# Modulated state-space mixer with a routed two-expert feed-forward layer

A Trainium2 kernel in raw Bass, and a series of changes to it. Each change is traced through the code, then its result is given.

For each of four batches the kernel normalizes and modulates the input, runs a convolution and a state-space scan, adds the residual, and routes every token to one of two experts. Pool scatters the modulated rows by expert into `rows_dram`, and sync loads them back as nine tiles of 256 rows into `sorted_rows`. Tensor transposes each tile into `xP`, scalar rounds it into `XShi`, and vector puts the remainder into `XSlo`. Eight hidden blocks then run `fc` and `proj` on tensor, the activation on scalar and vector, and accumulation on vector, with weights split the same way by scalar and pool. Buffers of the two phases share SBUF addresses, and counting semaphores such as `s_x2`, `s_sc1`, `s_xt` and `s_xhi` order all engines.

## The inputs

The reference program's inputs, by name, type and shape:

~~~text
L0_attn_x: float32 [4, 512, 512]
L0_attn_Wxproj: float32 [257, 512]
L0_attn_Winproj: float32 [128, 512]
L0_attn_Woutproj: float32 [512, 128]
L0_attn_conv_w: float32 [512, 1, 4]
L0_attn_conv_b: float32 [512]
L0_attn_A_log: float32 [128]
L0_attn_D: float32 [512]
L0_ffn_w_router: float32 [2, 512]
L0_ffn_w_fc: float32 [2, 2048, 512]
L0_ffn_w_proj: float32 [2, 512, 2048]
L0_c: float32 [4, 512]
L0_wmod: float32 [512, 3072]
~~~

## The kernel

This version passes the check below. Parts that the changes do not touch are left out, as marked.

~~~python
import concourse.bass as bass
from concourse import mybir
import numpy as np
from contextlib import ExitStack
F32 = mybir.dt.float32
F32R = mybir.dt.float32r
I32 = mybir.dt.int32
U32 = mybir.dt.uint32
ALU = mybir.AluOpType
ACT = mybir.ActivationFunctionType
P = 128
NB = 4
L = 512
DM = 512
S = 128
TAPS = 4
PAD = TAPS - 1
HID = 2048
NE = 2
TOK = NB * L
KT = DM // P
TJ = L // P
TILE = 256
SUB = TILE // P
NT = TOK // TILE + 1
ROWS = NT * TILE
HB = 256
NHB = HID // HB
HM = HB // P
CH = 8
ROW = DM + 8
XRING = 3
RING = 4
MODW = 3 * DM + 8
EPS = 1e-5
NO_TOKEN = 2 * TOK - 1
class Steps:
    def __init__(self, eng, sem):
        self.eng, self.sem, self.n = eng, sem, 0
    def mark(self, ins):
        ins.then_inc(self.sem, 1)
        self.n += 1
        return self.n
    def settle(self):
        self.eng.wait_ge(self.sem, self.n)
    def link(self, ins):
        self.mark(ins)
        self.settle()
def wait(eng, sem, count):
    if isinstance(count, int) and count <= 0:
        return
    eng.wait_ge(sem, count)
def build(nc, x, cT, wmod, wx, win, wout, conv_w, conv_b, A_log, Dvec, w_router, wffn, out):
    with ExitStack() as ctx:
        base = (nc.sbuf_base + 63) // 64 * 64
        def at(name, shape, dt, offset):
            return nc.alloc_sbuf_tensor_at(name, shape, dt, offset=base + offset)
        def sem(name):
            return ctx.enter_context(nc.semaphore(name))
        def psum(name):
            return ctx.enter_context(nc.psum_tensor(name, [P, 512], F32))
        CHB = CH * 512 * 4
# ... lines 63 to 65 left out
        XSB = KT * ROWS * 4
        o_acc = o_xs + 2 * XSB
        AB = HM * TILE * 4
# ... lines 69 to 84 left out
        res = at("res", [P, 2, TJ, ROW], F32, o_whi + CHB)
        z = at("z", [P, TJ, DM], F32, o_wlo + CHB)
        h2 = at("h2", [P, TJ, DM], F32, o_wlo + CHB + TJ * DM * 4)
        cur = [o_xs]
        def take(name, shape, dt=F32):
            o = cur[0]
            cur[0] += (int(np.prod(shape[1:])) * 4 + 31) // 32 * 32
            assert cur[0] <= o_const, cur[0] - o_const
            return at(name, shape, dt, o)
        o_bc = cur[0]
        bc = take("bc", [P, NB, MODW])
        x_in = take("x_in", [P, XRING, TJ, DM])
        u = take("u", [P, L])
        w1 = take("w1", [P, L])
        lw = take("lw", [P, L])
        delta = take("delta", [P, L])
        dA = take("dA", [P, L])
        o_wr = cur[0]
        Bu = take("Bu", [P, L])
        hs = take("hs", [P, L])
        hT = take("hT", [P, KT, L + PAD])
        o_xc = cur[0]
        xc = take("xc", [P, 2, KT, L])
        diag = take("diag", [P, NB, KT, P])
        woutg = take("woutg", [P, NB, DM])
        wx_sb = take("wx_sb", [P, KT, 2 * S + 1])
        wdb = take("wdb", [P, KT, P])
        win_sb = take("win_sb", [P, KT, S])
        wout_sb = take("wout_sb", [P, DM])
        junk = take("junk", [P, DM])
        slots = [o_bc, o_bc + KT * 2048, o_bc + 2 * KT * 2048, o_whi, o_whi + KT * 2048, o_wlo]
        wm = [at(f"wm{n}", [P, KT, 512], F32, o) for n, o in enumerate(slots)]
        wr = at("wr", [P, NE, DM], F32, o_wr)
        ga_bc = at("ga_bc", [P, NB, DM], F32, o_wlo + CHB + TJ * DM * 4)
        modrow = at("modrow", [NB, 4, DM], F32, o_raw)
# ... lines 120 to 122 left out
        def const(name, shape, dt=F32):
            o = cur[0]
            cur[0] += (int(np.prod(shape[1:])) * 4 + 31) // 32 * 32
            assert cur[0] <= top, cur[0] - top
            return at(name, shape, dt, o)
# ... lines 128 to 167 left out
        rank = const("rank", [P, TJ])
        pos = const("pos", [P, TJ])
        run = const("run", [P, 1])
        posI = const("posI", [P, TJ], I32)
        tokbat = const("tokbat", [P, NB * TJ, 2], I32)
        tokF = const("tokF", [P, NB * TJ])
        back = const("back", [P, NB * TJ])
        n0f = const("n0f", [P, 1])
        n0I = const("n0I", [P, 1], I32)
        gapf = const("gapf", [P, SUB])
        gapI = const("gapI", [P, SUB], I32)
        bank = [psum(f"bank{i}") for i in range(8)]
        pT = bank[0:2]
        pB, pC, pD, pX = bank[2:6]
        pR = bank[6:8]
        hP = bank[0:2]
        yP = bank[2:4]
        xP = bank[4:6]
        ga_dram = nc.dram_tensor("ga_rows", [NB, DM], F32, kind="Internal").ap()
        gb_dram = nc.dram_tensor("gb_rows", [NB, DM], F32, kind="Internal").ap()
        mod_dram = nc.dram_tensor("mod_rows", [NB, MODW], F32, kind="Internal").ap()
        rows_dram = nc.dram_tensor("sorted_tokens", [ROWS, DM], F32, kind="Internal").ap()
        res_dram = nc.dram_tensor("sorted_residuals", [ROWS, ROW], F32, kind="Internal").ap()
# ... lines 191 to 257 left out
        s_ea = sem("margin_exp_ready")
        s_tw = sem("top_weight_ready")
        s_pad = sem("residual_padding_ready")
        s_m1 = sem("expert_mask_ready")
        s_pf = sem("prefix_counts_done")
        s_rk = sem("ranks_ready")
        s_pos = sem("positions_ready")
        s_tid = sem("token_numbers_ready")
        s_n0 = sem("count_ready")
        s_dve = sem("dve_steps")
        s_xt = sem("sorted_transposed")
        s_xhi = sem("sorted_hi_ready")
        s_xlo = sem("sorted_lo_ready")
        s_whi = sem("weights_hi_ready")
        s_wlo = sem("weights_lo_ready")
        s_h = [sem(f"h_done{m}") for m in range(HM)]
        s_relu = [sem(f"relu_ready{m}") for m in range(HM)]
        s_q = [sem(f"twice_h_ready{m}") for m in range(HM)]
        s_ah = [sem(f"a_hi_ready{m}") for m in range(HM)]
# ... lines 277 to 280 left out
        s_yu = [sem(f"y_used{s}") for s in range(SUB)]
        s_fin = sem("final_steps")
        s_or = [sem(f"out_row_ready{s}") for s in range(SUB)]
        EARLY = {1: (0, 1, 2), 2: (3, 4, 5), 3: (6, 7)}
        DVE_H2 = (2, 3)
        def h2_by_pool(b):
            return [j for j in range(TJ) if not (b == NB - 1 and j in DVE_H2)]
        def z2_by_act(b):
            return [j for j in range(TJ) if not (b == NB - 1 and j in DVE_H2)]
        def out_bank(b, j):
            return pT[j % 2] if b == NB - 1 and j >= 2 else pR[j % 2]
        block = ctx.enter_context(nc.Block())
        @block.sync
        def _(sp):
            def load_wmod(n, row):
                sp.dma_start(wm[n][:, :, :], wmod[row]).then_inc(s_wm[n], 16)
            def load_x(b):
                wait(sp, s_x2, TJ * (b - XRING + 1))
                sp.dma_start(x_in[:, b % XRING], x[b]).then_inc(s_x[b], 16)
            sp.dma_start(c_sb[:, :], cT).then_inc(s_c, 16)
            load_wmod(0, 1)
            load_x(0)
            load_wmod(1, 0)
            for dst, src in ((cw[:, :, :], conv_w), (cb[:, :], conv_b), (Dv[:, :], Dvec), (Al[:, :], A_log)):
                sp.dma_start(dst, src).then_inc(s_small, 16)
            load_wmod(2, 2)
            for dst, src in ((wx_sb[:, :, :], wx), (win_sb[:, :, :], win), (wout_sb[:, :], wout)):
                sp.dma_start(dst, src).then_inc(s_wt, 16)
            load_x(1)
            load_wmod(3, 4)
            sp.dma_start(wr[:, :, :].rearrange("p e d -> p (e d)"),
                         w_router.rearrange("e d -> (e d)").partition_broadcast(P)).then_inc(s_wr, 16)
            load_x(2)
            load_wmod(4, 3)
            load_wmod(5, 5)
            sp.wait_ge(s_mr, 3)
            sp.dma_start(ga_dram, modrow[:, 2, :]).then_inc(s_md, 16)
            sp.wait_ge(s_md, 16)
            for b in range(NB):
                sp.dma_start(ga_bc[:, b, :], ga_dram[b].partition_broadcast(P)).then_inc(s_gbc, 16)
            load_x(3)
            sp.wait_ge(s_mr, 5)
            sp.dma_start(mod_dram, packed[:, :]).then_inc(s_md, 16)
            sp.wait_ge(s_md, 32)
            for b in range(NB):
                sp.dma_start(bc[:, b, :], mod_dram[b].partition_broadcast(P)).then_inc(s_bc[b], 16)
            sp.wait_ge(s_mr, 6)
            sp.dma_start(gb_dram, modrow[:, 3, :]).then_inc(s_md, 16)
            sp.wait_ge(s_md, 48)
            for i in range(2):
                sp.dma_start(raw[:, 4 * i:4 * i + 4], wffn[0][:, 4 * i:4 * i + 4]).then_inc(s_raw[i], 16)
            for i in range(2):
                sp.wait_ge(s_whi, 4 * i + 4)
                sp.wait_ge(s_wlo, 4 * i + 4)
                sp.dma_start(raw[:, 4 * i:4 * i + 4], wffn[1, :, 4 * i:4 * i + 4]).then_inc(s_raw[i], 16)
            sp.wait_ge(s_sc1, 16 * (NB * TJ + SUB))
            sp.wait_ge(s_x2, TJ * NB)
            for t in range(NT):
                sp.dma_start(sorted_rows[:, SUB * t:SUB * t + SUB],
                             rows_dram[TILE * t:TILE * t + TILE].rearrange("(s p) d -> p s d", p=P)).then_inc(s_xs[t], 16)
            with sp.Fori(2, NHB) as hb:
                for i in range(2):
                    sp.wait_ge(s_whi, CH * (hb - 1) + 4 * i + 4)
                    sp.wait_ge(s_wlo, CH * (hb - 1) + 4 * i + 4)
                    sp.dma_start(raw[:, 4 * i:4 * i + 4], wffn[hb, :, 4 * i:4 * i + 4]).then_inc(s_raw[i], 16)
            sp.wait_ge(s_whi, CH * NHB)
            sp.wait_ge(s_wlo, CH * NHB)
            sp.wait_ge(s_sc2, 16 * (NB * TJ + SUB))
            sp.wait_ge(s_yy[SUB - 1], NT * (NHB - 1))
            for t in range(NT):
                for s in range(SUB):
                    wait(sp, s_out[t % RING][s], 16 * (t // RING))
                    sp.dma_start(res_row[t % RING][s][:, :], res_dram[TILE * t + P * s:TILE * t + P * s + P, :]).then_inc(s_rr[t % RING][s], 16)
        @block.gpsimd
        def _(pool):
# ... lines 356 to 370 left out
            for b in range(NB):
                pool.tensor_tensor(woutg[:, b, :], wout_sb[:, :], ga_bc[:, b, :], ALU.mult).then_inc(s_wg, 1)
            pool.memset(res[:, :, :, DM:ROW], 0.0).then_inc(s_pad, 1)
            pool.wait_ge(s_pad, 1)
            def low(hb, c):
                pool.wait_ge(s_whi, CH * hb + c + 1)
                pool.tensor_tensor(Wlo[:, hb % 2, c, :], raw[:, c, :], Whi[:, hb % 2, c, :].bitcast(F32),
                                   ALU.subtract).then_inc(s_wlo, 1)
            for b in range(NB):
                wait(pool, s_sc2, 16 * TJ * (b - 1))
                pool.tensor_copy(res[:, b % 2, :, DM + 1:DM + 3].bitcast(I32), tokbat[:, TJ * b:TJ * b + TJ, :]).then_inc(s_tid, 1)
                for c in EARLY.get(b, ()):
                    low(0, c)
                pool.wait_ge(s_bc[b], 16)
                for n, j in enumerate(h2_by_pool(b)):
                    pool.wait_ge(s_lg, TJ * b + j + 1)
                    pool.tensor_tensor(h2[:, j, :], h2[:, j, :], bc[:, b, 0:DM], ALU.mult).then_inc(s_h2m, 1)
                    pool.wait_ge(s_h2m, TJ * b + n + 1)
                    pool.tensor_tensor(h2[:, j, :], h2[:, j, :], bc[:, b, DM:2 * DM], ALU.add).then_inc(s_h2, 1)
                pool.wait_ge(s_pos, b + 1)
                pool.wait_ge(s_h2, TJ * b + len(h2_by_pool(b)))
                for j in range(TJ):
                    if b == NB - 1 and j in DVE_H2:
                        pool.wait_ge(s_h2d, DVE_H2.index(j) + 1)
                    pool.indirect_dma_start(out=rows_dram, out_offset=bass.IndirectOffsetOnAxis(ap=posI[:, j:j + 1], axis=0),
                                            in_=h2[:, j, :], in_offset=None).then_inc(s_sc1, 16)
                if b == NB - 1:
                    pool.wait_ge(s_n0, 2)
                    for g in range(SUB):
                        pool.indirect_dma_start(out=rows_dram, out_offset=bass.IndirectOffsetOnAxis(ap=gapI[:, g:g + 1], axis=0),
                                                in_=gap[:, 0:DM], in_offset=None).then_inc(s_sc1, 16)
                pool.wait_ge(s_tw, b + 1)
                pool.wait_ge(s_tid, b + 1)
# ... lines 404 to 406 left out
            for g in range(SUB):
                pool.indirect_dma_start(out=res_dram, out_offset=bass.IndirectOffsetOnAxis(ap=gapI[:, g:g + 1], axis=0),
                                        in_=gap[:, :], in_offset=None).then_inc(s_sc2, 16)
            pool.wait_ge(s_sc1, 16 * (NB * TJ + SUB))
            with pool.Fori(1, NHB) as hb:
                with pool.Fori(0, CH) as c:
# ... lines 413 to 436 left out
        def _(act):
# ... lines 438 to 457 left out
            def normalize1(b):
                act.wait_ge(s_rs, b + 1)
                wait(act, s_zT, KT * b)
                for j in range(TJ):
                    act.activation(z[:, j, :], x_in[:, b % XRING, j, :], ACT.Identity, bias=nm[:, j:j + 1],
                                   scale=rs[:, j:j + 1]).then_inc(s_z, 1)
# ... lines 464 to 477 left out
            def exp_minus_abs(b):
                act.wait_ge(s_pd, b + 1)
                wait(act, s_dl, b)
                act.activation(u[:, :], pD[:, :], ACT.Abs).then_inc(s_ab, 1)
                act.wait_ge(s_ab, b + 1)
                act.activation(u[:, :], u[:, :], ACT.Exp, scale=-1.0).then_inc(s_u, 1)
            def log_part(b):
                act.wait_ge(s_w1, b + 1)
                act.activation(lw[:, :], w1[:, :], ACT.Ln).then_inc(s_lw, 1)
            def decay(b):
                act.wait_ge(s_dl, b + 1)
                wait(act, s_hm, b)
                act.activation(dA[:, :], delta[:, :], ACT.Exp, scale=Acol[:, 0:1]).then_inc(s_dA, 1)
            def guess2(b):
                act.wait_ge(s_ve2, b + 1)
                act.activation(lnv2[:, :], ve2[:, :], ACT.Ln).then_inc(s_l2, 1)
                act.wait_ge(s_l2, b + 1)
                act.activation(r02[:, :], lnv2[:, :], ACT.Exp, scale=-0.5).then_inc(s_r2, 1)
            def normalize2(b):
                act.wait_ge(s_rs2, b + 1)
                wait(act, s_sc1, 16 * TJ * b)
                for j in z2_by_act(b):
                    act.activation(h2[:, j, :], res[:, b % 2, j, 0:DM], ACT.Identity, bias=nm2[:, j:j + 1],
                                   scale=rs2[:, j:j + 1]).then_inc(s_z2, 1)
            def margin_exp(b):
                act.wait_ge(s_al, b + 1)
                act.activation(eal[:, :], al[:, :], ACT.Exp, scale=-1.0).then_inc(s_ea, 1)
            def diagonals(b):
                for k in range(KT):
                    act.activation(diag[:, b, k, :], ident[:, :], ACT.Identity, scale=Dga[:, k, b:b + 1]).then_inc(s_diag, 1)
            def split(hb, c):
                act.activation(Whi[:, hb % 2, c, :], raw[:, c, :], ACT.Copy).then_inc(s_whi, 1)
            act.preload_act_table_set("natural_log_exp_and_others")
# ... lines 511 to 529 left out
            for b in range(NB):
# ... lines 531 to 535 left out
                for c in EARLY.get(b, ()):
                    act.wait_ge(s_raw[c // 4], 16)
                    split(0, c)
                if b + 1 < NB:
# ... lines 540 to 549 left out
                if b + 2 < NB:
                    modulate1(b + 2)
                else:
                    margin_exp(b)
            def high_rows(t):
                for s in range(SUB * t, SUB * t + SUB):
                    act.wait_ge(s_xt, s + 1)
                    act.activation(XShi[:, :, P * s:P * s + P], xP[s % 2][:, :].rearrange("p (k t) -> p k t", k=KT),
                                   ACT.Copy).then_inc(s_xhi, 1)
            def job(hb, t):
                i = NT * hb + t
                for m in range(HM):
                    act.wait_ge(s_h[m], i + 1)
                    wait(act, s_q[m], i)
                    act.activation(relu_h[:, m, :], hP[m][:, 0:TILE], ACT.Relu).then_inc(s_relu[m], 1)
                for m in range(HM):
                    act.wait_ge(s_q[m], i + 1)
                    wait(act, s_au[m], i)
                    act.activation(ahi[:, m, :], twice_h[:, m, :], ACT.Square, scale=0.5).then_inc(s_ah[m], 1)
                    wait(act, s_al2[m], i)
                    act.activation(a_full[:, m, :], twice_h[:, m, :], ACT.Square, scale=0.5).then_inc(s_af[m], 1)
            high_rows(0)
            for t in range(NT):
                if t + 1 < NT:
                    high_rows(t + 1)
                job(0, t)
                if t == 1:
                    act.wait_ge(s_sc2, 16 * (NB * TJ + SUB))
                if t > 0:
                    act.wait_ge(s_raw[(t - 1) // 4], 32)
                    split(1, t - 1)
            with act.Fori(1, NHB - 1) as hb:
                job(hb, 0)
                act.wait_ge(s_yy[SUB - 1], NT * hb)
                for i in range(2):
                    with act.Fori(4 * i, 4 * i + 4) as c:
                        job(hb, c + 1)
                        act.wait_ge(s_raw[i], 16 * (hb + 2))
                        split(hb + 1, c)
            with act.Fori(0, NT) as t:
                job(NHB - 1, t)
        @block.tensor
        def _(pe):
            def mod_row(r):
                wait(pe, s_mr, r - 1)
                if r >= 4:
                    pe.wait_ge(s_x2, r - 1)
                pe.wait_ge(s_wm[r], 16)
                for k in range(KT):
                    mm = pe.matmul(pR[r % 2][0:NB, :], sc[:, NB * k:NB * k + NB], wm[r][:, k, :],
                                   start=(k == 0), stop=(k == KT - 1))
                mm.then_inc(s_mm, 1)
            def mod_columns(rows):
                for n in rows:
                    for k in range(KT):
                        o = NB * (KT * n + k)
                        mm = pe.transpose(pX[:, o:o + NB], modrow[0:NB, n, P * k:P * k + P], ident[0:NB, 0:NB])
                mm.then_inc(s_mc, 1)
            def transposes1(b, ks=range(KT)):
                for k in ks:
                    wait(pe, s_hT, KT * b + k - 1)
                    for j in range(TJ):
                        if k == 0:
                            pe.wait_ge(s_z, TJ * b + j + 1)
                        mm = pe.transpose(pT[k % 2][:, P * j:P * j + P], z[:, j, P * k:P * k + P], ident[:, :])
                    mm.then_inc(s_zT, 1)
            def delta_product(b):
                wait(pe, s_dl, b)
                for k in range(KT):
                    pe.wait_ge(s_hT, KT * b + k + 1)
                    mm = pe.matmul(pD[:, :], wdb[:, k, :], hT[:, k, PAD:PAD + L], start=(k == 0), stop=(k == KT - 1))
                mm.then_inc(s_pd, 1)
            def B_C_products(b):
                wait(pe, s_hm, b)
                for n, bk in enumerate((pB, pC)):
                    for k in range(KT):
                        mm = pe.matmul(bk[:, :], wx_sb[:, k, S * n:S * n + S], hT[:, k, PAD:PAD + L],
                                       start=(k == 0), stop=(k == KT - 1))
                    mm.then_inc(s_pb, 1)
            def state_product(b):
                for k in range(KT):
                    pe.wait_ge(s_cv, KT * b + k + 1)
                    mm = pe.matmul(pX[:, :], win_sb[:, k, :], xc[:, b % 2, k, :], start=(k == 0), stop=(k == KT - 1))
                mm.then_inc(s_px, 1)
            def mixer_output(b):
                if b == 0:
                    pe.wait_ge(s_mr, 4)
                pe.wait_ge(s_hm, b + 1)
                pe.wait_ge(s_wg, b + 1)
                pe.wait_ge(s_diag, KT * (b + 1))
                for j in range(TJ):
                    if j < 2:
                        wait(pe, s_rk, b)
                    elif b < NB - 1:
                        pe.wait_ge(s_x2, TJ * b + j - 1)
                    else:
                        pe.wait_ge(s_hT, KT * NB)
                    bank_j = out_bank(b, j)
                    tokens = slice(P * j, P * j + P)
                    pe.matmul(bank_j[:, :], hs[:, tokens], woutg[:, b, :], start=True, stop=False)
                    for m in range(KT):
                        mm = pe.matmul(bank_j[:, P * m:P * m + P], xc[:, b % 2, m, tokens], diag[:, b, m, :],
                                       start=False, stop=(m == KT - 1))
                    mm.then_inc(s_y, 1)
            def prefix(b):
                if b == 0:
                    pe.wait_ge(s_g5, 1)
                pe.wait_ge(s_m1, b + 1)
                pe.wait_ge(s_x2, TJ * (b + 1))
                pe.matmul(pR[0][:, 0:TJ], before[:, :], m1[:, :], start=True, stop=True).then_inc(s_pf, 1)
                pe.matmul(pR[1][:, 0:TJ], ones[:, :], m1[:, :], start=True, stop=True).then_inc(s_pf, 1)
            pe.wait_ge(s_silu, 1)
            mod_row(0)
            mod_row(1)
            pe.wait_ge(s_const, 8)
            pe.wait_ge(s_mr, 2)
            mod_columns((0, 1))
            mod_row(2)
            transposes1(0)
            pe.wait_ge(s_wdb, 1)
            delta_product(0)
            B_C_products(0)
            pe.wait_ge(s_mr, 3)
            pe.wait_ge(s_cols, 1)
            mod_columns((2,))
            mod_row(3)
            pe.wait_ge(s_cols, 2)
            state_product(0)
            transposes1(1)
            for b in range(NB):
                mixer_output(b)
                if b + 1 < NB:
                    delta_product(b + 1)
                if b == 0:
                    mod_row(4)
                    mod_row(5)
                if b + 1 < NB:
                    B_C_products(b + 1)
                    state_product(b + 1)
                if b + 2 < NB:
                    transposes1(b + 2, (0, 1))
                prefix(b)
                if b + 2 < NB:
                    transposes1(b + 2, (2, 3))
            def transpose_rows(t):
                for s in range(SUB * t, SUB * t + SUB):
                    pe.wait_ge(s_xs[t], 16)
                    wait(pe, s_xhi, s - 1)
                    wait(pe, s_xlo, s - 1)
                    for k in range(KT):
                        mm = pe.transpose(xP[s % 2][:, P * k:P * k + P], sorted_rows[:, s, P * k:P * k + P], ident[:, :])
                    mm.then_inc(s_xt, 1)
            PARTS = ((0, 0), (0, 1), (1, 0))
            W, XS, A = (Whi, Wlo), (XShi, XSlo), (ahi, alo)
            def fc(par, hb, t):
                i = NT * hb + t
                def body(e):
                    for m in range(HM):
                        n = 0
                        for k in range(KT):
                            for wp, xp in PARTS:
                                o = HB * (k % 2) + P * m
                                mm = pe.matmul(hP[m][:, 0:TILE], W[wp][:, par, 2 * e + k // 2, o:o + P],
                                               XS[xp][:, k, bass.ds(t * TILE, TILE)],
                                               start=(n == 0), stop=(n == 3 * KT - 1))
                                n += 1
                        mm.then_inc(s_h[m], 1)
                for m in range(HM):
                    wait(pe, s_q[m], i)
                with pe.If(n0 > t * TILE):
                    body(0)
                with pe.Else():
                    body(1)
            def proj(par, hb, t):
                i = NT * hb + t
                def body(e, subs):
                    for m in range(HM):
                        for s in range(SUB):
                            if s not in subs:
                                if m == HM - 1:
                                    pe.matmul(yP[s][:, :], ahi[:, m, P * s:P * s + P], Whi[:, par, 4 + 2 * e + m, :],
                                              start=True, stop=True).then_inc(s_yy[s], 1)
                                continue
                            for n, (ap, wp) in enumerate(PARTS):
                                mm = pe.matmul(yP[s][:, :], A[ap][:, m, P * s:P * s + P], W[wp][:, par, 4 + 2 * e + m, :],
                                               start=(m == 0 and n == 0), stop=(m == HM - 1 and n == 2))
                            if m == HM - 1:
                                mm.then_inc(s_yy[s], 1)
                        if m < HM - 1:
                            mm.then_inc(s_au[m], 1)
                for m in range(HM):
                    pe.wait_ge(s_al2[m], i + 1)
                for s in range(SUB):
                    wait(pe, s_yu[s], i)
                with pe.If(n0 > t * TILE):
                    with pe.If(n0 > t * TILE + P):
                        body(0, (0, 1))
                    with pe.Else():
                        body(0, (0,))
                with pe.Else():
                    with pe.If(n0 > t * TILE - P):
                        body(1, (1,))
                    with pe.Else():
                        body(1, (0, 1))
            def fc_weights_ready(hb):
                pe.wait_ge(s_whi, CH * hb + CH // 2)
                pe.wait_ge(s_wlo, CH * hb + CH // 2)
            def proj_weights_ready(hb):
                pe.wait_ge(s_whi, CH * (hb + 1))
                pe.wait_ge(s_wlo, CH * (hb + 1))
            def rest_of_block(par, hb, last=False):
                fc(par, hb, 1)
                proj_weights_ready(hb)
                proj(par, hb, 0)
                with pe.Fori(2, NT) as t:
                    fc(par, hb, t)
                    proj(par, hb, t - 1)
                if not last:
                    fc_weights_ready(hb + 1)
                    fc(1 - par, hb + 1, 0)
                proj(par, hb, NT - 1)
            pe.wait_ge(s_rk, NB)
            transpose_rows(0)
            pe.wait_ge(s_n0, 2)
            n0 = pe.value_load(n0I[0:1, 0:1], min_val=0, max_val=TOK)
            fc_weights_ready(0)
            proj_weights_ready(0)
            for t in range(NT):
                if t + 1 < NT:
                    transpose_rows(t + 1)
                pe.wait_ge(s_xhi, SUB * (t + 1))
                pe.wait_ge(s_xlo, SUB * (t + 1))
                fc(0, 0, t)
                if t > 0:
                    proj(0, 0, t - 1)
            fc_weights_ready(1)
            fc(1, 1, 0)
            proj(0, 0, NT - 1)
            with pe.Fori(0, NHB // 2 - 1) as pair:
                rest_of_block(1, 2 * pair + 1)
                rest_of_block(0, 2 * pair + 2)
            rest_of_block(1, NHB - 1, last=True)
        @block.vector
        def _(dve):
# ... lines 794 to 805 left out
            def newton1_steps(b):
                def first():
                    dve.wait_ge(s_r0, b + 1)
                    wait(dve, s_z, TJ * b)
                    own.mark(dve.tensor_tensor(tt[:, :], r0[:, :], r0[:, :], ALU.mult))
                    dve.wait_ge(s_sumsq, TJ * (b - 1))
                    own.link(dve.tensor_scalar(ve[:, :], sumsq[:, :], 1.0 / DM, EPS, ALU.mult, ALU.add))
                def second():
                    own.mark(dve.tensor_tensor(tt[:, :], tt[:, :], ve[:, :], ALU.mult))
                def third():
                    own.settle()
                    own.mark(dve.tensor_scalar(tt[:, :], tt[:, :], -0.5, 1.5, ALU.mult, ALU.add))
                def fourth():
                    own.settle()
                    own.link(dve.tensor_tensor(rs[:, :], r0[:, :], tt[:, :], ALU.mult))
                    dve.tensor_tensor(nm[:, :], nmean[:, :], rs[:, :], ALU.mult).then_inc(s_rs, 1)
                return first, second, third, fourth
            def newton(vet, guess, tmp, rst, mvt, nmt, ready):
                own.link(dve.tensor_tensor(tmp[:, :], guess[:, :], guess[:, :], ALU.mult))
                own.link(dve.tensor_tensor(tmp[:, :], tmp[:, :], vet[:, :], ALU.mult))
                own.link(dve.tensor_scalar(tmp[:, :], tmp[:, :], -0.5, 1.5, ALU.mult, ALU.add))
                own.link(dve.tensor_tensor(rst[:, :], guess[:, :], tmp[:, :], ALU.mult))
                dve.scalar_tensor_tensor(nmt[:, :], mvt[:, :, 0], -1.0, rst[:, :], ALU.mult, ALU.mult).then_inc(ready, 1)
            def stats1(b):
                dve.wait_ge(s_x[b], 16)
                wait(dve, s_rs, b)
                stats(lambda j: x_in[:, b % XRING, j, :], st, mv, ve, s_zz)
            def newton1(b):
                dve.wait_ge(s_r0, b + 1)
                dve.wait_ge(s_zz, b + 1)
                wait(dve, s_z, TJ * b)
                newton(ve, r0, tt, rs, mv, nm, s_rs)
# ... lines 838 to 849 left out
            def softplus_residue(b):
                dve.wait_ge(s_u, b + 1)
                wait(dve, s_lw, b)
                dve.tensor_scalar(w1[:, :], u[:, :], 1.0, None, ALU.add).then_inc(s_w1, 1)
                dve.wait_ge(s_w1, b + 1)
                own.link(dve.scalar_tensor_tensor(u[:, :], w1[:, :], -1.0, u[:, :], ALU.add, ALU.subtract))
            def softplus(b):
                dve.wait_ge(s_lw, b + 1)
                own.link(dve.tensor_tensor(lw[:, :], lw[:, :], u[:, :], ALU.subtract))
                wait(dve, s_dA, b)
                dve.scalar_tensor_tensor(delta[:, :], pD[:, :], 0.0, lw[:, :], ALU.max, ALU.add).then_inc(s_dl, 1)
            def scan(b):
                p = b - 1
                dve.wait_ge(s_dl, b + 1)
                dve.wait_ge(s_pb, 2 * b + 1)
                own.mark(dve.tensor_tensor(Bu[:, :], delta[:, :], pB[:, :], ALU.mult))
# ... lines 866 to 868 left out
                dve.wait_ge(s_px, b + 1)
                dve.tensor_tensor(Bu[:, :], Bu[:, :], pX[:, :], ALU.mult).then_inc(s_bu, 1)
                if p >= 0:
                    counts(p)
                dve.wait_ge(s_bu, b + 1)
                dve.wait_ge(s_dA, b + 1)
                wait(dve, s_y, TJ * b)
                own.mark(dve.tensor_tensor_scan(hs[:, :], dA[:, :], Bu[:, :], 0.0, ALU.mult, ALU.add))
                if p >= 0:
                    ranks(p)
                own.settle()
                dve.wait_ge(s_pb, 2 * b + 2)
                dve.tensor_tensor(hs[:, :], hs[:, :], pC[:, :], ALU.mult).then_inc(s_hm, 1)
                if p >= 0:
                    positions(p)
                    top_weight(p)
            def residual(b, j):
                dve.wait_ge(s_y, TJ * b + j + 1)
                dve.tensor_tensor(res[:, b % 2, j, 0:DM], out_bank(b, j)[:, :], x_in[:, b % XRING, j, :], ALU.add).then_inc(s_x2, 1)
            def stats2(b):
                dve.wait_ge(s_x2, TJ * (b + 1))
                wait(dve, s_rs2, b)
                rows = lambda j: res[:, b % 2, j, 0:DM]
                if b == NB - 1:
                    own.mark(dve.bn_stats(st2[:, TJ - 1, :], rows(TJ - 1)))
                    rows = None
                stats(rows, st2, mv2, ve2, s_ve2)
            def newton2(b):
                dve.wait_ge(s_r2, b + 1)
                dve.wait_ge(s_ve2, b + 1)
                wait(dve, s_z2, TJ * b)
                newton(ve2, r02, tt2, rs2, mv2, nm2, s_rs2)
# ... lines 901 to 913 left out
            def row_candidates(b):
                dve.wait_ge(s_m1, b + 1)
                own.link(dve.tensor_tensor(pos[:, :], m1[:, :], back[:, TJ * b:TJ * b + TJ], ALU.mult))
                own.mark(dve.tensor_tensor(pos[:, :], pos[:, :], tokF[:, TJ * b:TJ * b + TJ], ALU.add))
            def counts(b):
                dve.wait_ge(s_pf, 2 * b + 2)
                own.mark(dve.tensor_tensor_scan(incl[:, :], ones[:, 0:TJ], pR[1][:, 0:TJ], run[:, 0:1], ALU.mult, ALU.add))
            def ranks(b):
                own.settle()
                own.mark(dve.tensor_copy(run[:, :], incl[:, TJ - 1:TJ]))
                own.link(dve.tensor_tensor(rank[:, :], incl[:, :], pR[1][:, 0:TJ], ALU.subtract))
                dve.tensor_tensor(rank[:, :], rank[:, :], pR[0][:, 0:TJ], ALU.add).then_inc(s_rk, 1)
            def positions(b):
                dve.wait_ge(s_rk, b + 1)
                wait(dve, s_sc1, 16 * TJ * b)
                wait(dve, s_sc2, 16 * TJ * b)
                dve.tensor_tensor(posI[:, :], pos[:, :], rank[:, :], ALU.subtract).then_inc(s_pos, 1)
            def top_weight(b):
                dve.wait_ge(s_ea, b + 1)
                own.link(dve.tensor_scalar(den[:, :], eal[:, :], 1.0, None, ALU.add))
                dve.wait_ge(s_pad, 1)
                dve.reciprocal(res[:, b % 2, :, DM:DM + 1], den[:, :].rearrange("p (j o) -> p j o", o=1)).then_inc(s_tw, 1)
            def clamp(g, sg, ab, signal):
                own.link(dve.tensor_scalar(sg, g, 0.0, 2.0, ALU.is_ge, ALU.mult))
                own.link(dve.scalar_tensor_tensor(ab, g, -1.0, g, ALU.mult, ALU.max))
                own.link(dve.tensor_scalar(ab, ab, 0.25, None, ALU.max))
                dve.scalar_tensor_tensor(g, sg, -1.0, ab, ALU.add, ALU.mult).then_inc(signal, 1)
            def mod_row(r, dst, one):
                dve.wait_ge(s_mm, r + 1)
                return dve.tensor_scalar(dst, pR[r % 2][0:NB, :], one, None, ALU.add)
            def clamp_row(n):
                clamp(modrow[0:NB, n, :], junk[0:NB, :], modrow[0:NB, 0, :], s_mr)
            def columns(lo, hi, n):
                dve.wait_ge(s_mc, n)
                return dve.tensor_copy(cols[:, lo:hi, :, :].rearrange("p n k b -> p (n k b)"),
                                       pX[:, KT * NB * lo:KT * NB * hi])
# ... lines 950 to 955 left out
            dve.tensor_tensor(sc[:, :], c_sb[:, :], sct[:, :], ALU.mult).then_inc(s_silu, 1)
            dve.memset(packed[:, 3 * DM:MODW], 0.0).then_inc(s_dconst, 1)
            dve.memset(eps_col[:, :], EPS).then_inc(s_dconst, 1)
            stats1(0)
            newton1(0)
            mod_row(0, modrow[0:NB, 1, :], 1.0).then_inc(s_mr, 1)
            mod_row(1, modrow[0:NB, 0, :], 0.0).then_inc(s_mr, 1)
            dve.wait_ge(s_wt, 48)
            for k in range(KT):
# ... lines 965 to 989 left out
            for b in range(NB):
                nxt = b + 1 < NB
                scan(b)
                if b == 0:
                    own.link(mod_row(3, packed[0:NB, 0:DM], 1.0))
                    dve.tensor_tensor(packed[0:NB, 2 * DM:3 * DM], packed[0:NB, 0:DM], wdiff[0:NB, :], ALU.mult).then_inc(s_mr, 1)
                wait(dve, s_sc2, 16 * TJ * (b - 1))
                taps = {}
# ... lines 998 to 1028 left out
                if b == NB - 1:
                    dve.wait_ge(s_rs2, b + 1)
                    dve.wait_ge(s_sc1, 16 * TJ * b)
                    for j in DVE_H2:
                        z2_done[j] = own.mark(dve.tensor_scalar(h2[:, j, :], res[:, b % 2, j, 0:DM], rs2[:, j:j + 1],
                                                                nm2[:, j:j + 1], ALU.mult, ALU.add))
                margins(b)
                if b == NB - 1:
# ... lines 1037 to 1044 left out
                    for j in DVE_H2:
                        dve.wait_ge(s_lg, TJ * b + j + 1)
                        own.link(dve.tensor_tensor(h2[:, j, :], h2[:, j, :], bc[:, b, 0:DM], ALU.mult))
                        dve.tensor_tensor(h2[:, j, :], h2[:, j, :], bc[:, b, DM:2 * DM], ALU.add).then_inc(s_h2d, 1)
                    top_weight(b)
                if b == 0:
                    dve.wait_ge(s_g5, 1)
                    clamp_row(3)
            def low_rows(t):
                for s in range(SUB * t, SUB * t + SUB):
                    dve.wait_ge(s_xhi, s + 1)
                    dve.tensor_tensor(XSlo[:, :, P * s:P * s + P], xP[s % 2][:, :].rearrange("p (k t) -> p k t", k=KT),
                                      XShi[:, :, P * s:P * s + P].bitcast(F32), ALU.subtract).then_inc(s_xlo, 1)
            def twice(hb, t):
                i = NT * hb + t
                for m in range(HM):
                    dve.wait_ge(s_relu[m], i + 1)
                    wait(dve, s_af[m], i)
                    dve.tensor_tensor(twice_h[:, m, :], relu_h[:, m, :], hP[m][:, 0:TILE], ALU.add).then_inc(s_q[m], 1)
            def low(hb, t):
                i = NT * hb + t
                for m in range(HM):
                    dve.wait_ge(s_af[m], i + 1)
                    wait(dve, s_au[m], i)
                    dve.tensor_tensor(alo[:, m, :], a_full[:, m, :], ahi[:, m, :].bitcast(F32),
                                      ALU.subtract).then_inc(s_al2[m], 1)
            def accumulate(mode, hb, t):
                i = NT * hb + t
                for s in range(SUB):
                    dve.wait_ge(s_yy[s], i + 1)
                    sub = acc[:, bass.ds(SUB * t + s, 1), :].rearrange("p o d -> p (o d)")
                    if mode == "first":
                        dve.tensor_copy(sub, yP[s][:, :]).then_inc(s_yu[s], 1)
                    else:
                        dve.tensor_tensor(sub, sub, yP[s][:, :], ALU.add).then_inc(s_yu[s], 1)
# ... lines 1080 to 1086 left out
                                             ALU.mult).then_inc(s_fin, 1)
                for s in range(SUB):
                    sub, row = acc[:, SUB * t + s, :], res_row[t % RING][s]
                    dve.wait_ge(s_fin, SUB * t + s + 1)
                    dve.tensor_tensor(sub, sub, row[:, 0:DM], ALU.add).then_inc(s_or[s], 1)
            def finish_block(mode, hb):
                twice(hb, 0)
                accumulate(mode, hb - 1, NT - 1)
                low(hb, 0)
            low_rows(0)
            for t in range(NT):
                if t + 1 < NT:
                    low_rows(t + 1)
                twice(0, t)
                if t > 0:
                    accumulate("first", 0, t - 1)
                low(0, t)
            finish_block("first", 1)
            with dve.Fori(1, NHB - 1) as hb:
                with dve.Fori(1, NT) as t:
                    twice(hb, t)
                    accumulate("add", hb, t - 1)
                    low(hb, t)
                finish_block("add", hb + 1)
# ... lines 1111 to 1117 left out
def kernel(**inputs):
# ... lines 1119 to 1121 left out
    def rows(m):
        return m.reshape(m.shape[0] // P, P, -1).transpose(1, 0, 2)
# ... lines 1124 to 1141 left out
    args = [nc.dram_tensor(k, v.shape, mybir.dt.from_np(v.dtype), kind="ExternalInput").ap() for k, v in arrays.items()]
    out = nc.dram_tensor("out", (TOK, DM), F32, kind="ExternalOutput").ap()
# ... lines 1144 to 1147 left out
~~~

## The check

Each version is built for the chip and then run in the instruction-level simulator with its race detector on. The run must end, and the outputs must be finite and agree with the reference within bounds. A version can fail by a data race (a PSUM bank conflict among them), a semaphore race, a deadlock, NaN or inf, wrong values, a read of memory that it has not written, or a refusal by the build. The simulator fills memory that was never written with NaN and refuses most reads of bytes that still belong to an earlier tile.

## Change 1, to the kernel above

~~~diff
--- before.py
+++ after.py
@@ -30,6 +30,7 @@
 CH = 8
 ROW = DM + 8
 XRING = 3
+FIRST = 2
 RING = 4
 MODW = 3 * DM + 8
 EPS = 1e-5
@@ -91,8 +92,6 @@
             cur[0] += (int(np.prod(shape[1:])) * 4 + 31) // 32 * 32
             assert cur[0] <= o_const, cur[0] - o_const
             return at(name, shape, dt, o)
-        o_bc = cur[0]
-        bc = take("bc", [P, NB, MODW])
         x_in = take("x_in", [P, XRING, TJ, DM])
         u = take("u", [P, L])
         w1 = take("w1", [P, L])
@@ -107,6 +106,9 @@
         xc = take("xc", [P, 2, KT, L])
         diag = take("diag", [P, NB, KT, P])
         woutg = take("woutg", [P, NB, DM])
+        o_bc = cur[0]
+        assert o_bc + (NB - 1) * MODW * 4 >= o_acc + FIRST * SUB * DM * 4
+        bc = take("bc", [P, NB, MODW])
         wx_sb = take("wx_sb", [P, KT, 2 * S + 1])
         wdb = take("wdb", [P, KT, P])
         win_sb = take("win_sb", [P, KT, S])
@@ -174,6 +176,8 @@
         back = const("back", [P, NB * TJ])
         n0f = const("n0f", [P, 1])
         n0I = const("n0I", [P, 1], I32)
+        firstf = const("firstf", [P, 1])
+        firstI = const("firstI", [P, 1], I32)
         gapf = const("gapf", [P, SUB])
         gapI = const("gapI", [P, SUB], I32)
         bank = [psum(f"bank{i}") for i in range(8)]
@@ -264,6 +268,7 @@
         s_pos = sem("positions_ready")
         s_tid = sem("token_numbers_ready")
         s_n0 = sem("count_ready")
+        s_first = sem("early_count_ready")
         s_dve = sem("dve_steps")
         s_xt = sem("sorted_transposed")
         s_xhi = sem("sorted_hi_ready")
@@ -287,6 +292,10 @@
             return [j for j in range(TJ) if not (b == NB - 1 and j in DVE_H2)]
         def z2_by_act(b):
             return [j for j in range(TJ) if not (b == NB - 1 and j in DVE_H2)]
+        def next_rows(t):
+            return (t, t + 1) if t == FIRST else (t + 1,) if FIRST < t < NT - 1 else ()
+        def split_after(t):
+            return range(FIRST) if t == FIRST else (t - 1,) if t > FIRST else ()
         def out_bank(b, j):
             return pT[j % 2] if b == NB - 1 and j >= 2 else pR[j % 2]
         block = ctx.enter_context(nc.Block())
@@ -297,6 +306,10 @@
             def load_x(b):
                 wait(sp, s_x2, TJ * (b - XRING + 1))
                 sp.dma_start(x_in[:, b % XRING], x[b]).then_inc(s_x[b], 16)
+            def load_rows(tiles):
+                for t in tiles:
+                    sp.dma_start(sorted_rows[:, SUB * t:SUB * t + SUB],
+                                 rows_dram[TILE * t:TILE * t + TILE].rearrange("(s p) d -> p s d", p=P)).then_inc(s_xs[t], 16)
             sp.dma_start(c_sb[:, :], cT).then_inc(s_c, 16)
             load_wmod(0, 1)
             load_x(0)
@@ -329,15 +342,20 @@
             sp.wait_ge(s_md, 48)
             for i in range(2):
                 sp.dma_start(raw[:, 4 * i:4 * i + 4], wffn[0][:, 4 * i:4 * i + 4]).then_inc(s_raw[i], 16)
+            sp.wait_ge(s_x2, TJ * NB)
+            sp.wait_ge(s_first, 1)
+            early_rows = sp.value_load(firstI[0:1, 0:1], min_val=0, max_val=(NB - 1) * L)
+            with sp.If(early_rows > FIRST * TILE - 1):
+                sp.wait_ge(s_sc1, 16 * (NB - 1) * TJ)
+            with sp.Else():
+                sp.wait_ge(s_sc1, 16 * (NB * TJ + SUB))
+            load_rows(range(FIRST))
             for i in range(2):
                 sp.wait_ge(s_whi, 4 * i + 4)
                 sp.wait_ge(s_wlo, 4 * i + 4)
                 sp.dma_start(raw[:, 4 * i:4 * i + 4], wffn[1, :, 4 * i:4 * i + 4]).then_inc(s_raw[i], 16)
             sp.wait_ge(s_sc1, 16 * (NB * TJ + SUB))
-            sp.wait_ge(s_x2, TJ * NB)
-            for t in range(NT):
-                sp.dma_start(sorted_rows[:, SUB * t:SUB * t + SUB],
-                             rows_dram[TILE * t:TILE * t + TILE].rearrange("(s p) d -> p s d", p=P)).then_inc(s_xs[t], 16)
+            load_rows(range(FIRST, NT))
             with sp.Fori(2, NHB) as hb:
                 for i in range(2):
                     sp.wait_ge(s_whi, CH * (hb - 1) + 4 * i + 4)
@@ -568,16 +586,17 @@
                     act.activation(ahi[:, m, :], twice_h[:, m, :], ACT.Square, scale=0.5).then_inc(s_ah[m], 1)
                     wait(act, s_al2[m], i)
                     act.activation(a_full[:, m, :], twice_h[:, m, :], ACT.Square, scale=0.5).then_inc(s_af[m], 1)
-            high_rows(0)
+            for t in range(FIRST):
+                high_rows(t)
             for t in range(NT):
-                if t + 1 < NT:
-                    high_rows(t + 1)
+                for n in next_rows(t):
+                    high_rows(n)
                 job(0, t)
-                if t == 1:
+                if t == FIRST:
                     act.wait_ge(s_sc2, 16 * (NB * TJ + SUB))
-                if t > 0:
-                    act.wait_ge(s_raw[(t - 1) // 4], 32)
-                    split(1, t - 1)
+                for c in split_after(t):
+                    act.wait_ge(s_raw[c // 4], 32)
+                    split(1, c)
             with act.Fori(1, NHB - 1) as hb:
                 job(hb, 0)
                 act.wait_ge(s_yy[SUB - 1], NT * hb)
@@ -769,18 +788,21 @@
                     fc(1 - par, hb + 1, 0)
                 proj(par, hb, NT - 1)
             pe.wait_ge(s_rk, NB)
-            transpose_rows(0)
+            for t in range(FIRST):
+                transpose_rows(t)
             pe.wait_ge(s_n0, 2)
             n0 = pe.value_load(n0I[0:1, 0:1], min_val=0, max_val=TOK)
             fc_weights_ready(0)
             proj_weights_ready(0)
             for t in range(NT):
-                if t + 1 < NT:
-                    transpose_rows(t + 1)
+                if t == FIRST:
+                    proj(0, 0, t - 1)
+                for n in next_rows(t):
+                    transpose_rows(n)
                 pe.wait_ge(s_xhi, SUB * (t + 1))
                 pe.wait_ge(s_xlo, SUB * (t + 1))
                 fc(0, 0, t)
-                if t > 0:
+                if t > 0 and t != FIRST:
                     proj(0, 0, t - 1)
             fc_weights_ready(1)
             fc(1, 1, 0)
~~~

The change moves `bc` behind `woutg`, and lets sync, scalar and tensor load, transpose and round the first `FIRST` tiles before the rest, with sync branching on `firstI`. Two things are to be checked: whether `firstI` is written and `s_first` raised before sync's `wait_ge(s_first, 1)` must pass, and whether the vector engine's `low_rows` and `accumulate` calls follow the new order of `transpose_rows` and `proj`.

The names `firstI` and `s_first` are new in this diff, so all their uses stand in it: `firstI = const("firstI", [P, 1], I32)`, `s_first = sem("early_count_ready")`, the `sp.value_load` and `sp.wait_ge(s_first, 1)`. None of these writes the tile, and none is a `then_inc`. The count stays 0, and sync stops in front of `load_rows(range(FIRST))`.

The vector engine still runs `low_rows(2)` in front of `twice(0, 1)`. Its first wait there is `s_xhi` at 5, raised by `high_rows(2)`, which scalar issues after `job(0, 1)`. That job waits for `s_q[0]` at 2, which comes from `twice(0, 1)`. This is a second circle, but it needs tiles 0 and 1 to be loaded, so sync's wait is met first.

With sync stopped, `s_xs[0]` stays 0 while `transpose_rows(0)` waits for 16. `s_xt` stays 0 while `high_rows(0)` waits for 1, and `s_xhi` stays 0 while `low_rows(0)` waits for 1. The chain ends at a count that nothing raises, so every engine behind it stands still.

Verdict: it deadlocks.

Result: the version deadlocked.

~~~text
DeadlockException: Deadlock detected!
simulate(): machine quiescent with 41 timeline(s) still parked — deadlock:
  core 0 I-1002: parked on SemWait { wait: SyncWait { sync_type: semaphore, id: 219, ant_name: Some("sorted_transposed"), wait_mode: sem_ge_imm, wait_value: Some(1), wait_reg: None }, receive_overhead_ns: 8 }
  core 0 I-1004: parked on DeviceAcquire { device: Engine { engine: Activation, component: WAIT_STAGE }, role: OTHER, parts: DeviceParts { mask: 65535, mode: 0 } }
  core 0 I-1006: parked on DeviceAcquire { device: Engine { engine: Activation, component: WAIT_STAGE }, role: OTHER, parts: DeviceParts { mask: 65535, mode: 0 } }
  core 0 I-1008: parked on DeviceAcquire { device: Engine { engine: Activation, component: WAIT_STAGE }, role: OTHER, parts: DeviceParts { mask: 65535, mode: 0 } }
[cut]
~~~

## Change 2, to the kernel above

This one passes the check and is taken as given; a later change starts from it.

~~~diff
--- before.py
+++ after.py
@@ -174,6 +174,8 @@
         back = const("back", [P, NB * TJ])
         n0f = const("n0f", [P, 1])
         n0I = const("n0I", [P, 1], I32)
+        firstf = const("firstf", [P, 1])
+        firstI = const("firstI", [P, 1], I32)
         gapf = const("gapf", [P, SUB])
         gapI = const("gapI", [P, SUB], I32)
         bank = [psum(f"bank{i}") for i in range(8)]
@@ -264,6 +266,7 @@
         s_pos = sem("positions_ready")
         s_tid = sem("token_numbers_ready")
         s_n0 = sem("count_ready")
+        s_first = sem("early_count_ready")
         s_dve = sem("dve_steps")
         s_xt = sem("sorted_transposed")
         s_xhi = sem("sorted_hi_ready")
~~~

## Change 3, on top of change 2

~~~diff
--- before.py
+++ after.py
@@ -30,6 +30,7 @@
 CH = 8
 ROW = DM + 8
 XRING = 3
+FIRST = 2
 RING = 4
 MODW = 3 * DM + 8
 EPS = 1e-5
@@ -91,8 +92,6 @@
             cur[0] += (int(np.prod(shape[1:])) * 4 + 31) // 32 * 32
             assert cur[0] <= o_const, cur[0] - o_const
             return at(name, shape, dt, o)
-        o_bc = cur[0]
-        bc = take("bc", [P, NB, MODW])
         x_in = take("x_in", [P, XRING, TJ, DM])
         u = take("u", [P, L])
         w1 = take("w1", [P, L])
@@ -107,6 +106,9 @@
         xc = take("xc", [P, 2, KT, L])
         diag = take("diag", [P, NB, KT, P])
         woutg = take("woutg", [P, NB, DM])
+        o_bc = cur[0]
+        assert o_bc + (NB - 1) * MODW * 4 >= o_acc + FIRST * SUB * DM * 4
+        bc = take("bc", [P, NB, MODW])
         wx_sb = take("wx_sb", [P, KT, 2 * S + 1])
         wdb = take("wdb", [P, KT, P])
         win_sb = take("win_sb", [P, KT, S])
@@ -290,6 +292,10 @@
             return [j for j in range(TJ) if not (b == NB - 1 and j in DVE_H2)]
         def z2_by_act(b):
             return [j for j in range(TJ) if not (b == NB - 1 and j in DVE_H2)]
+        def next_rows(t):
+            return (t, t + 1) if t == FIRST else (t + 1,) if FIRST < t < NT - 1 else ()
+        def split_after(t):
+            return range(FIRST) if t == FIRST else (t - 1,) if t > FIRST else ()
         def out_bank(b, j):
             return pT[j % 2] if b == NB - 1 and j >= 2 else pR[j % 2]
         block = ctx.enter_context(nc.Block())
@@ -300,6 +306,10 @@
             def load_x(b):
                 wait(sp, s_x2, TJ * (b - XRING + 1))
                 sp.dma_start(x_in[:, b % XRING], x[b]).then_inc(s_x[b], 16)
+            def load_rows(tiles):
+                for t in tiles:
+                    sp.dma_start(sorted_rows[:, SUB * t:SUB * t + SUB],
+                                 rows_dram[TILE * t:TILE * t + TILE].rearrange("(s p) d -> p s d", p=P)).then_inc(s_xs[t], 16)
             sp.dma_start(c_sb[:, :], cT).then_inc(s_c, 16)
             load_wmod(0, 1)
             load_x(0)
@@ -332,15 +342,20 @@
             sp.wait_ge(s_md, 48)
             for i in range(2):
                 sp.dma_start(raw[:, 4 * i:4 * i + 4], wffn[0][:, 4 * i:4 * i + 4]).then_inc(s_raw[i], 16)
+            sp.wait_ge(s_x2, TJ * NB)
+            sp.wait_ge(s_first, 1)
+            early_rows = sp.value_load(firstI[0:1, 0:1], min_val=0, max_val=(NB - 1) * L)
+            with sp.If(early_rows > FIRST * TILE - 1):
+                sp.wait_ge(s_sc1, 16 * (NB - 1) * TJ)
+            with sp.Else():
+                sp.wait_ge(s_sc1, 16 * (NB * TJ + SUB))
+            load_rows(range(FIRST))
             for i in range(2):
                 sp.wait_ge(s_whi, 4 * i + 4)
                 sp.wait_ge(s_wlo, 4 * i + 4)
                 sp.dma_start(raw[:, 4 * i:4 * i + 4], wffn[1, :, 4 * i:4 * i + 4]).then_inc(s_raw[i], 16)
             sp.wait_ge(s_sc1, 16 * (NB * TJ + SUB))
-            sp.wait_ge(s_x2, TJ * NB)
-            for t in range(NT):
-                sp.dma_start(sorted_rows[:, SUB * t:SUB * t + SUB],
-                             rows_dram[TILE * t:TILE * t + TILE].rearrange("(s p) d -> p s d", p=P)).then_inc(s_xs[t], 16)
+            load_rows(range(FIRST, NT))
             with sp.Fori(2, NHB) as hb:
                 for i in range(2):
                     sp.wait_ge(s_whi, CH * (hb - 1) + 4 * i + 4)
@@ -571,16 +586,17 @@
                     act.activation(ahi[:, m, :], twice_h[:, m, :], ACT.Square, scale=0.5).then_inc(s_ah[m], 1)
                     wait(act, s_al2[m], i)
                     act.activation(a_full[:, m, :], twice_h[:, m, :], ACT.Square, scale=0.5).then_inc(s_af[m], 1)
-            high_rows(0)
+            for t in range(FIRST):
+                high_rows(t)
             for t in range(NT):
-                if t + 1 < NT:
-                    high_rows(t + 1)
+                for n in next_rows(t):
+                    high_rows(n)
                 job(0, t)
-                if t == 1:
+                if t == FIRST:
                     act.wait_ge(s_sc2, 16 * (NB * TJ + SUB))
-                if t > 0:
-                    act.wait_ge(s_raw[(t - 1) // 4], 32)
-                    split(1, t - 1)
+                for c in split_after(t):
+                    act.wait_ge(s_raw[c // 4], 32)
+                    split(1, c)
             with act.Fori(1, NHB - 1) as hb:
                 job(hb, 0)
                 act.wait_ge(s_yy[SUB - 1], NT * hb)
@@ -772,18 +788,21 @@
                     fc(1 - par, hb + 1, 0)
                 proj(par, hb, NT - 1)
             pe.wait_ge(s_rk, NB)
-            transpose_rows(0)
+            for t in range(FIRST):
+                transpose_rows(t)
             pe.wait_ge(s_n0, 2)
             n0 = pe.value_load(n0I[0:1, 0:1], min_val=0, max_val=TOK)
             fc_weights_ready(0)
             proj_weights_ready(0)
             for t in range(NT):
-                if t + 1 < NT:
-                    transpose_rows(t + 1)
+                if t == FIRST:
+                    proj(0, 0, t - 1)
+                for n in next_rows(t):
+                    transpose_rows(n)
                 pe.wait_ge(s_xhi, SUB * (t + 1))
                 pe.wait_ge(s_xlo, SUB * (t + 1))
                 fc(0, 0, t)
-                if t > 0:
+                if t > 0 and t != FIRST:
                     proj(0, 0, t - 1)
             fc_weights_ready(1)
             fc(1, 1, 0)
@@ -926,6 +945,9 @@
                 own.mark(dve.tensor_copy(run[:, :], incl[:, TJ - 1:TJ]))
                 own.link(dve.tensor_tensor(rank[:, :], incl[:, :], pR[1][:, 0:TJ], ALU.subtract))
                 dve.tensor_tensor(rank[:, :], rank[:, :], pR[0][:, 0:TJ], ALU.add).then_inc(s_rk, 1)
+                if b == NB - 2:
+                    own.link(dve.tensor_scalar(firstf[:, :], run[:, :], -1.0, float((NB - 1) * L), ALU.mult, ALU.add))
+                    dve.tensor_copy(firstI[:, :], firstf[:, :]).then_inc(s_first, 1)
             def positions(b):
                 dve.wait_ge(s_rk, b + 1)
                 wait(dve, s_sc1, 16 * TJ * b)
@@ -1096,12 +1118,15 @@
                 twice(hb, 0)
                 accumulate(mode, hb - 1, NT - 1)
                 low(hb, 0)
-            low_rows(0)
+            for t in range(FIRST):
+                low_rows(t)
             for t in range(NT):
-                if t + 1 < NT:
-                    low_rows(t + 1)
+                if t == FIRST:
+                    accumulate("first", 0, t - 1)
+                for n in next_rows(t):
+                    low_rows(n)
                 twice(0, t)
-                if t > 0:
+                if t > 0 and t != FIRST:
                     accumulate("first", 0, t - 1)
                 low(0, t)
             finish_block("first", 1)
~~~

The change moves `bc` behind `woutg` and starts the first `FIRST` sorted tiles early when `firstI` counts enough rows from the first three batches. Two things are to be checked: whether `early_rows` and `s_sc1` at `16 * (NB - 1) * TJ` together guarantee that the loaded rows have landed, and whether the early writes to `sorted_rows`, `XShi` and `XSlo` avoid bytes still to be read, `bc[:, NB - 1]` included.

`ranks(2)` leaves the masked tokens of batches 0 to 2 in `run`, and 1536 minus that in `firstI` before `s_first` rises. A token with `m1` 0 gets row `tokF` minus `rank`, so unmasked tokens fill rows 0, 1, 2 onward. `early_rows > FIRST * TILE - 1` therefore means that batches 0 to 2 fill rows 0 to 511. Their twelve scatters add 192 to `s_sc1`. Batch 3's scatters cannot pad that count: they wait for `s_pos` at 4, and `positions(3)` first waits for `s_sc1` at 192. The other branch waits for 288, all eighteen scatters.

In bytes from `o_xs`, `XShi` and `XSlo` end at 73,728, which is `o_acc`, and `bc` starts at 79,936. The early tiles end at 81,920, over parts of `woutg` and `bc[:, 0]`; `bc[:, NB - 1]` starts at 98,464. `woutg` and the mixer buffers under `XShi` and `XSlo` are last read before `s_x2` reaches 16. Batch 0's modulation precedes its scatters. Sync waits for both counts before loading, so no byte still to be read is overwritten.

Verdict: it passes the check.

Result: the version passed the check.

## Change 4, on top of change 3

~~~diff
--- before.py
+++ after.py
@@ -788,8 +788,7 @@
                     fc(1 - par, hb + 1, 0)
                 proj(par, hb, NT - 1)
             pe.wait_ge(s_rk, NB)
-            for t in range(FIRST):
-                transpose_rows(t)
+            transpose_rows(0)
             pe.wait_ge(s_n0, 2)
             n0 = pe.value_load(n0I[0:1, 0:1], min_val=0, max_val=TOK)
             fc_weights_ready(0)
~~~

The change replaces the tensor engine's loop over the first `FIRST` tiles with the single call `transpose_rows(0)`. Two things are to be checked: whether `transpose_rows` is still issued for every tile before `fc(0, 0, t)` waits on that tile's `s_xhi` and `s_xlo`, and whether `s_xt` reaches each count that `high_rows` waits for in the scalar engine's order.

`next_rows(t)` returns `()` for t = 0 and t = 1, `(2, 3)` for t = 2, and `(t + 1,)` for t = 3 to 7. Tensor's calls are now `transpose_rows(0)` in front of its loop and tiles 2 to 8 inside it, so tile 1 is never transposed. At t = 0 the waits are for `s_xhi` and `s_xlo` at 2, which tile 0 supplies, and `fc(0, 0, 0)` is issued. At t = 1 the wait is for `s_xhi` at 4.

`transpose_rows(0)` raises `s_xt` twice, once for each of its `SUB` = 2 row groups. Scalar still runs `high_rows(0)` and `high_rows(1)` before `job(0, 0)`. `high_rows(1)` begins at s = 2 and waits for `s_xt` at 3, while the count is 2, so `s_xhi` stays at 2.

Tensor's next transposes are those of tile 2, behind its own wait for `s_xhi` at 4. Scalar waits for tensor at 3 of `s_xt`, and tensor waits for scalar at 4 of `s_xhi`. Vector stops in `low_rows(1)`, which waits for `s_xhi` at 3. No engine can move on.

Verdict: it deadlocks.

Result: the version deadlocked.

~~~text
DeadlockException: Deadlock detected!
simulate(): machine quiescent with 19 timeline(s) still parked — deadlock:
  core 0 I-1006: parked on SemWait { wait: SyncWait { sync_type: semaphore, id: 219, ant_name: Some("sorted_transposed"), wait_mode: sem_ge_imm, wait_value: Some(3), wait_reg: None }, receive_overhead_ns: 8 }
  core 0 I-1008: parked on DeviceAcquire { device: Engine { engine: Activation, component: WAIT_STAGE }, role: OTHER, parts: DeviceParts { mask: 65535, mode: 0 } }
  core 0 I-1010: parked on DeviceAcquire { device: Engine { engine: Activation, component: WAIT_STAGE }, role: OTHER, parts: DeviceParts { mask: 65535, mode: 0 } }
  core 0 I-1012: parked on DeviceAcquire { device: Engine { engine: Activation, component: WAIT_STAGE }, role: OTHER, parts: DeviceParts { mask: 65535, mode: 0 } }
[cut]
~~~

## Change 5, on top of change 3

~~~diff
--- before.py
+++ after.py
@@ -92,6 +92,8 @@
             cur[0] += (int(np.prod(shape[1:])) * 4 + 31) // 32 * 32
             assert cur[0] <= o_const, cur[0] - o_const
             return at(name, shape, dt, o)
+        o_bc = cur[0]
+        bc = take("bc", [P, NB, MODW])
         x_in = take("x_in", [P, XRING, TJ, DM])
         u = take("u", [P, L])
         w1 = take("w1", [P, L])
@@ -106,9 +108,6 @@
         xc = take("xc", [P, 2, KT, L])
         diag = take("diag", [P, NB, KT, P])
         woutg = take("woutg", [P, NB, DM])
-        o_bc = cur[0]
-        assert o_bc + (NB - 1) * MODW * 4 >= o_acc + FIRST * SUB * DM * 4
-        bc = take("bc", [P, NB, MODW])
         wx_sb = take("wx_sb", [P, KT, 2 * S + 1])
         wdb = take("wdb", [P, KT, P])
         win_sb = take("win_sb", [P, KT, S])
~~~

The change moves `bc` and `o_bc` back to the front of the `take` area, before `x_in`, and drops the assertion on `o_bc`. Two things are to be checked: whether the last reads of `bc[:, NB - 1]` finish before `high_rows` and `low_rows` write `XShi` and `XSlo`, and whether the buffers now under the early part of `sorted_rows` have had their last reads before `load_rows(range(FIRST))`.

With `bc` first in the `take` area, `bc[:, 3]` starts 3 × 1544 × 4 = 18,528 bytes after `o_xs`. `XShi` lies there too, with 9,216 bytes for each k. `high_rows(0)` and `high_rows(1)` write columns 0 to 511; at k = 2 these are bytes 18,432 to 20,480, over the first 488 values of `bc[:, 3, 0:DM]`. Pool multiplies batch 3's `h2` rows 0 and 1 by those values, and vector the rows in `DVE_H2`, after `margins(b)`.

When `early_rows` exceeds 511, sync loads after `s_x2` at 16, `s_first` at 1 and `s_sc1` at 192. Tensor adds `s_rk` at 4, and scalar comes from `margin_exp(3)`. The count 192 is the twelve scatters of batches 0 to 2; the waits for `s_h2` and `s_h2d` stand before batch 3's scatters, which lie beyond it.

Bytes 73,728 to 81,920, under the early `sorted_rows`, now belong to `xc`. Its last reads, in `mixer_output(3)`, precede `s_x2` at 16, so that place holds. The multiplies, however, can read `bc` bytes that already belong to `XShi`.

Verdict: it reads memory that it has not written, or goes out of bounds.

Result: the version read memory that it had not written, or went out of bounds.

~~~text
RuntimeError: Attempt to read data for sbuf tensor bc_80 (id: 37) accessed memory that's potentially conflicting with
  - XShi_52 (line 58, 
~~~
